# A change to a kernel

A Trainium2 kernel in raw Bass. Each change is traced through the code before it is run; then its result is given, and at the end why.

## The kernel

This version passes the check below.

~~~python
from contextlib import ExitStack
import concourse.bass as bass
from concourse import mybir
P = 128
F32 = mybir.dt.float32
F32R = mybir.dt.float32r
BF16 = mybir.dt.bfloat16
ALU = mybir.AluOpType
ACT = mybir.ActivationFunctionType
AX_X = mybir.AxisListType.X
LN_EPS = 1e-5
INT8_MAX = 127.0
SCALE_FLOOR = 1e-12
ROUND = 12582912.0
PARTS = 4
GROUP_AT = dict(stats=0, rstd=0, shift=1, norm=2, turn=3, move=6, hidden=7, relu=8, sums=8, gates=9,
                sigmoid=11, gated=10, high=12, low=13, mid=7, tap0=9, tap2=10)
MIX_AT = ((11, 15, 19), (11, 15, 19), (11, 15, 19), (12, 14, 15))
ITEM_AT = dict(stats=1, rstd=2, centre=1, keep=3, scale=3, round=3, turn=5, ints=5, product=7, out=9,
               fin=13)
GROUP_AT_LAST = dict(stats=0, rstd=0, shift=0, norm=1, turn=4, move=4, hidden=5, relu=8, sums=6,
                     gates=9, sigmoid=11, gated=11, high=11, low=12, mid=8, tap0=10, tap2=11)
ITEM_AT_NEXT_TO_LAST = dict(stats=1, rstd=2, centre=1, keep=3, scale=3, round=4, turn=5, ints=6,
                            product=9, out=9, fin=12)
ITEM_AT_LAST = dict(stats=1, rstd=2, centre=3, keep=4, scale=3, round=4, turn=5, ints=7, product=6,
                    out=12, fin=7)
FIN_ON_DVE = 10
TXT_AT = dict(stats=0, rstd=4, shift=4, norm=7, turn=10, move=9, hidden=11, relu=11, uv=9, gates=12,
              sigmoid=14)
RHS_AT = dict(round=11, turn=17, out=21)
WARM_FIRST = 5
WARM_FROM = 8
WARM_LAST = (1, 1, 1, 2, 2, 0, 2, 5, 7, 0, 2, 1, 1, 1)
def early_fusion_kernel(nc, x, ws, wt, txt, par, rhs, out, B, HI, T, D, ND, GH, R):
    CB = D // P
    KC = CB * ND
    L = HI + T
    PAIR = 2 * P
    HALVES = HI // PAIR
    GROUPS = B * HALVES
    ITEMS_PER_B = HALVES + 1
    ITEMS = B * ITEMS_PER_B
    TB = B * T
    assert HALVES == 2 and CB == 2 and KC == CB * PARTS == 8 and ND == 2 * (KC // PARTS) and GH + 2 * R == P
    C_WCAT = 0
    C_CONV = C_WCAT + CB * P
    C_OUTB = C_CONV + CB * 3
    C_B1 = C_OUTB + CB
    C_B2 = C_B1 + 1
    C_W2 = C_B2 + 1
    C_OUTW = C_W2 + R
    PAR = C_OUTW + D
    def item(j):
        b, i = divmod(j, ITEMS_PER_B)
        return b, i, (2 if i < HALVES else 1), (P if i < HALVES else T)
    LAST = ITEMS - ITEMS_PER_B
    def item_tick(j):
        b, i = divmod(j, ITEMS_PER_B)
        return KC * HALVES * (b + 1) + MIX_AT[b][i]
    def item_at(j):
        b, _ = divmod(j, ITEMS_PER_B)
        return ITEM_AT if b < B - 2 else ITEM_AT_NEXT_TO_LAST if b < B - 1 else ITEM_AT_LAST
    TICKS = max(item_tick(j) + max(item_at(j).values()) for j in range(ITEMS)) + 1
    def groups(tick, stage):
        return [g for g in range(GROUPS)
                if KC * (g + 1) + (GROUP_AT if g < GROUPS - 1 else GROUP_AT_LAST)[stage] == tick]
    def items(tick, stage):
        return [j for j in range(ITEMS) if item_tick(j) + item_at(j)[stage] == tick]
    def mixers(tick):
        return [j for j in range(ITEMS) if item_tick(j) == tick]
    PER = KC // PARTS
    RANGES = [(0, PAIR - 1), (PAIR - 1, L)]
    GLOB_RANGES = [(0, PAIR), (PAIR, L)]
    with ExitStack() as ctx:
        def sb(name, shape, dt=F32):
            return ctx.enter_context(nc.sbuf_tensor(name, shape, dt))
        def sem(name):
            return ctx.enter_context(nc.semaphore(name))
        x_sb = sb("x_sb", [P, GROUPS, KC, PAIR])
        ws_sb = sb("ws_sb", [P, CB, D])
        wt_sb = sb("wt_sb", [P, ND, D])
        w_tok = sb("w_tok", [P, KC, D])
        txt_sb = sb("txt_sb", [T, B, D])
        par_sb = sb("par_sb", [P, PAR])
        rhs_sb = sb("rhs_sb", [P, CB, D])
        ident = sb("ident", [P, P])
        ones = sb("ones", [P, PAIR])
        warm = sb("warm", [P, 1])
        exponent = sb("exponent", [P, 8])
        stats1 = sb("stats1", [P, GROUPS * 2 + B, 6])
        mv1 = sb("mv1", [P, GROUPS * 2 + B, 2])
        rstd1 = sb("rstd1", [P, GROUPS * 2 + B])
        shift1 = sb("shift1", [P, GROUPS * 2 + B])
        xn = sb("xn", [P, 2, 2, D])
        xn_txt = sb("xn_txt", [T, B, D])
        xnT = sb("xnT", [P, CB, B, L + 2])
        convT = sb("convT", [P, 2, CB, L])
        hid = sb("hid", [GH, 2, PAIR])
        gate = sb("gate", [R, 2, PAIR])
        us = sb("us", [R, 2, PAIR])
        us_txt = sb("us_txt", [R, 2, T])
        hid_txt = sb("hid_txt", [GH, TB])
        gate_txt = sb("gate_txt", [R, TB])
        u_txt = sb("u_txt", [P, TB])
        v_txt = sb("v_txt", [P, TB])
        csum = sb("csum", [P, 2, L])
        glob = sb("glob", [R, 2, L])
        glob3 = sb("glob3", [3 * R, 2, L], F32R)
        outw3 = sb("outw3", [3 * R, D], F32R)
        stats2 = sb("stats2", [P, ITEMS, 2, 6])
        mv2 = sb("mv2", [P, ITEMS, 2, 2])
        rstd2 = sb("rstd2", [P, ITEMS, 2])
        nmean2 = sb("nmean2", [P, ITEMS, 2])
        amax = sb("amax", [P, ITEMS, 2])
        lscale = sb("lscale", [P, ITEMS, 2])
        qmul = sb("qmul", [P, ITEMS, 2])
        xc = sb("xc", [P, 4, 2, D])
        v = sb("v", [P, 2, 2, D])
        qT = sb("qT", [P, 2, CB, PAIR], BF16)
        h2 = sb("h2", [P, 4, 2, D])
        tmp = sb("tmp", [P, 2, 2, D])
        fin = sb("fin", [P, 4, 2, D])
        rmax = sb("rmax", [P, CB])
        rscale = sb("rscale", [P, CB])
        rinv = sb("rinv", [P, CB])
        vr = sb("vr", [P, CB, D])
        rdiag = sb("rdiag", [P, CB, P])
        qrhs = sb("qrhs", [P, CB, D], BF16)
        rs_row = sb("rs_row", [P, D])
        def bank(name):
            return ctx.enter_context(nc.psum_tensor(name, [P, 512], F32))
        h_ps = [bank(f"h_ps{n}") for n in range(4)]
        xt_ps = bank("xt_ps")
        uvg_ps = bank("uvg_ps")
        qt_ps = bank("qt_ps")
        acc_ps = bank("acc_ps")
        def h_of(g):
            return h_ps[g % 4][:, :].rearrange("p (t c) -> p t c", t=2)
        def h_item(j):
            b, i, _, _ = item(j)
            if i == HALVES and b == B - 2:
                return h_of(HALVES * b)
            if i == HALVES and b == B - 1:
                return h_of(HALVES * b - 1)
            return h_of(HALVES * b + min(i, HALVES - 1))
        def wait_fin(eng, j):
            if j < FIN_ON_DVE:
                eng.wait_ge(fin_pool, j + 1)
            else:
                eng.wait_ge(fin_dve, j - FIN_ON_DVE + 1)
        xt_v = xt_ps[:, :].rearrange("p (c t) -> p c t", c=CB)
        qt_v = qt_ps[:, :].rearrange("p (c t) -> p c t", c=CB)
        acc_v = acc_ps[:, :].rearrange("p (t c) -> p t c", t=2)
        wcat = par_sb[:, C_WCAT:C_CONV].rearrange("p (c m) -> p c m", c=CB)
        conv = par_sb[:, C_CONV:C_OUTB].rearrange("p (c k) -> p c k", c=CB)
        outb = par_sb[:, C_OUTB:C_B1]
        b1 = par_sb[0:GH, C_B1:C_B1 + 1]
        b2 = par_sb[0:R, C_B2:C_B2 + 1]
        w2 = par_sb[0:GH, C_W2:C_OUTW]
        outw = par_sb[0:R, C_OUTW:PAR]
        HID, URO, VRO = slice(0, GH), slice(GH, GH + R), slice(GH + R, P)
        LOADS = [PARTS, 2] + [1] * (GROUPS - 2)
        x_loaded = [[sem(f"x_loaded{g}_{n}") for n in range(LOADS[g])] for g in range(GROUPS)]
        ws_loaded = [sem(f"ws_loaded{c}") for c in range(CB)]
        wt_loaded = [sem(f"wt_loaded{n}") for n in range(2)]
        warm_done = sem("warm_done")
        txt_loaded = sem("txt_loaded")
        par_loaded = sem("par_loaded")
        rhs_loaded = sem("rhs_loaded")
        out_stored = [sem(f"out_stored{n}") for n in range(4)]
        ident_zero = sem("ident_zero")
        ident_ready = sem("ident_ready")
        ones_ready = sem("ones_ready")
        edges_ready = sem("edges_ready")
        exponent_ready = sem("exponent_ready")
        w_tok_ready = sem("w_tok_ready")
        dve_step = sem("dve_step")
        pool_step = sem("pool_step")
        txt_var = sem("txt_var")
        txt_rstd = sem("txt_rstd")
        txt_shift = sem("txt_shift")
        txt_normed = sem("txt_normed")
        txt_turned = sem("txt_turned")
        txt_xnT = sem("txt_xnT")
        txt_uvg = sem("txt_uvg")
        txt_hid = sem("txt_hid")
        txt_uv = sem("txt_uv")
        txt_gate_ps = sem("txt_gate_ps")
        txt_gate = sem("txt_gate")
        rhs_rounded = sem("rhs_rounded")
        rhs_turned = sem("rhs_turned")
        rhs_ready = sem("rhs_ready")
        tok_done = sem("tok_done")
        var1_ready = sem("var1_ready")
        rstd1_ready = sem("rstd1_ready")
        shift1_ready = sem("shift1_ready")
        xn_ready = sem("xn_ready")
        xt_done = sem("xt_done")
        xnT_ready = sem("xnT_ready")
        uvg_done = sem("uvg_done")
        hid_ready = sem("hid_ready")
        us_ready = sem("us_ready")
        us_txt_ready = sem("us_txt_ready")
        gate_done = sem("gate_done")
        gate_ready = sem("gate_ready")
        glob_ready = sem("glob_ready")
        glob_high = sem("glob_high")
        glob_low = sem("glob_low")
        outw_high = sem("outw_high")
        conv_start = sem("conv_start")
        conv_tap0 = sem("conv_tap0")
        conv_ready = sem("conv_ready")
        mix_done = sem("mix_done")
        var2_ready = sem("var2_ready")
        rstd2_ready = sem("rstd2_ready")
        nmean2_ready = sem("nmean2_ready")
        xc_ready = sem("xc_ready")
        qmul_ready = sem("qmul_ready")
        v_ready = sem("v_ready")
        qt_done = sem("qt_done")
        qT_ready = sem("qT_ready")
        acc_done = sem("acc_done")
        acc_read = sem("acc_read")
        h2_ready = sem("h2_ready")
        fin_pool = sem("fin_pool")
        fin_dve = sem("fin_dve")
        block = ctx.enter_context(nc.Block())
        @block.sync
        def _(sp):
            def load_x(g, n):
                k = slice(n * KC // LOADS[g], (n + 1) * KC // LOADS[g])
                sp.dma_start(x_sb[:, g, k, :], x[g, :, k, :]).then_inc(x_loaded[g][n], 16)
            sp.dma_start(ws_sb[:, 0, :], ws[:, 0, :]).then_inc(ws_loaded[0], 16)
            load_x(0, 0)
            load_x(0, 1)
            sp.dma_start(ws_sb[:, 1, :], ws[:, 1, :]).then_inc(ws_loaded[1], 16)
            load_x(0, 2)
            load_x(0, 3)
            load_x(1, 0)
            sp.dma_start(txt_sb[:, :, :], txt.rearrange("b t d -> t b d")).then_inc(txt_loaded, 16)
            load_x(1, 1)
            sp.dma_start(par_sb[:, :], par).then_inc(par_loaded, 16)
            sp.dma_start(rhs_sb[:, :, :], rhs).then_inc(rhs_loaded, 16)
            for g in range(2, GROUPS):
                load_x(g, 0)
            for j in range(ITEMS):
                b, i, nt, rows = item(j)
                wait_fin(sp, j)
                src = fin[0:rows, j % 4, 0:nt, :]
                dst = out[b, i * PAIR:i * PAIR + nt * rows, :].rearrange("(t p) c -> p t c", t=nt)
                sp.dma_start(dst, src).then_inc(out_stored[j % 4], 16)
            for n in range(4):
                sp.wait_ge(out_stored[n], 16 * (ITEMS // 4))
        @block.gpsimd
        def _(pool):
            steps = [0]
            def then_wait(ins):
                steps[0] += 1
                ins.then_inc(pool_step, 1)
                pool.wait_ge(pool_step, steps[0])
            nc.gpsimd.memset(ident[:, :], 0.0).then_inc(ident_zero, 1)
            pool.wait_ge(ident_zero, 1)
            nc.gpsimd.affine_select(out=ident[:, :], in_=ident[:, :], compare_op=ALU.not_equal, fill=1.0,
                                    base=0, pattern=[[-1, P]], channel_multiplier=1).then_inc(ident_ready, 1)
            then_wait(nc.gpsimd.memset(exponent[:, :], -0.5))
            def rsqrt(out_ap, var_ap, done):
                then_wait(nc.gpsimd.tensor_scalar(out_ap, var_ap, LN_EPS, None, ALU.add))
                nc.gpsimd.tensor_tensor(out_ap, out_ap, exponent[0:out_ap.shape[0], 0:out_ap.shape[1]],
                                        ALU.pow).then_inc(done, 1)
            def gated(g):
                b, half = divmod(g, HALVES)
                if half == 0 and b >= 2:
                    pool.wait_ge(glob_high, 2 * HALVES * (b - 1))
                    pool.wait_ge(glob_low, HALVES * (b - 1))
                pool.wait_ge(gate_ready, g + 1)
                pool.wait_ge(us_ready, g + 1)
                at = half * PAIR
                nc.gpsimd.tensor_tensor(glob[:, b % 2, at:at + PAIR], gate[:, g % 2, :], us[:, g % 2, :],
                                        ALU.mult).then_inc(glob_ready, 1)
                if half == HALVES - 1:
                    if b == 0:
                        pool.wait_ge(txt_gate, 1)
                    pool.wait_ge(us_txt_ready, b + 1)
                    nc.gpsimd.tensor_tensor(glob[:, b % 2, HI:L], gate_txt[:, b * T:(b + 1) * T],
                                            us_txt[:, b % 2, :], ALU.mult).then_inc(glob_ready, 1)
            for tick in range(TICKS):
                if tick == TXT_AT["rstd"]:
                    pool.wait_ge(txt_var, 1)
                    rsqrt(rstd1[0:T, 2 * GROUPS:2 * GROUPS + B], mv1[0:T, 2 * GROUPS:2 * GROUPS + B, 1], txt_rstd)
                for g in groups(tick, "rstd"):
                    pool.wait_ge(var1_ready, g + 1)
                    rsqrt(rstd1[:, 2 * g:2 * g + 2], mv1[:, 2 * g:2 * g + 2, 1], rstd1_ready)
                for j in items(tick, "rstd"):
                    _, _, nt, rows = item(j)
                    pool.wait_ge(var2_ready, j + 1)
                    rsqrt(rstd2[0:rows, j, 0:nt], mv2[0:rows, j, 0:nt, 1], rstd2_ready)
                for j in items(tick, "round"):
                    _, _, nt, rows = item(j)
                    pool.wait_ge(qmul_ready, j + 1)
                    if j >= 2:
                        pool.wait_ge(qt_done, j - 1)
                    for t in range(nt):
                        last = nc.gpsimd.tensor_scalar(v[0:rows, j % 2, t, :], xc[0:rows, j % 4, t, :],
                                                       qmul[0:rows, j, t:t + 1], ROUND, ALU.mult, ALU.add)
                    last.then_inc(v_ready, 1)
                for g in groups(tick, "gated"):
                    gated(g)
                for j in items(tick, "fin"):
                    if j < FIN_ON_DVE:
                        _, _, nt, rows = item(j)
                        pool.wait_ge(acc_read, j + 1)
                        pool.wait_ge(h2_ready, j + 1)
                        if j >= 4:
                            pool.wait_ge(out_stored[j % 4], 16 * (j // 4))
                        nc.gpsimd.tensor_tensor(fin[0:rows, j % 4, 0:nt, :], tmp[0:rows, j % 2, 0:nt, :],
                                                h2[0:rows, j % 4, 0:nt, :], ALU.add).then_inc(fin_pool, 1)
        @block.scalar
        def _(act):
            for n in range(2):
                act.dma_start(wt_sb[:, n * PER:(n + 1) * PER, :], wt[:, n * PER:(n + 1) * PER, :]).then_inc(wt_loaded[n], 16)
            act.wait_ge(ones_ready, 1)
            nc.scalar.activation(warm[:, :], ones[:, 0:1], ACT.Sigmoid).then_inc(warm_done, 1)
            def txt_norm():
                act.wait_ge(txt_shift, 1)
                act.wait_ge(txt_rstd, 1)
                for b in range(B):
                    n = 2 * GROUPS + b
                    last = nc.scalar.activation(xn_txt[:, b, :], txt_sb[:, b, :], ACT.Identity,
                                                scale=rstd1[0:T, n:n + 1], bias=shift1[0:T, n:n + 1])
                last.then_inc(txt_normed, 1)
            def txt_move():
                act.wait_ge(txt_turned, 1)
                for c, ps in enumerate((xt_ps, qt_ps)):
                    nc.scalar.activation(xnT[:, c, :, 1 + HI:1 + L],
                                         ps[:, 0:TB].rearrange("p (b t) -> p b t", b=B),
                                         ACT.Copy).then_inc(txt_xnT, 1)
            def txt_relu():
                act.wait_ge(txt_uvg, 1)
                act.wait_ge(par_loaded, 16)
                nc.scalar.activation(hid_txt[:, :], uvg_ps[HID, 0:TB], ACT.Relu, bias=b1).then_inc(txt_hid, 1)
            def outw_split():
                act.wait_ge(par_loaded, 16)
                for n in (0, 1):
                    nc.scalar.activation(outw3[n * R:(n + 1) * R, :], outw, ACT.Copy).then_inc(outw_high, 1)
            def txt_sigmoid():
                act.wait_ge(txt_gate_ps, 1)
                nc.scalar.activation(gate_txt[:, :], uvg_ps[0:R, 0:TB], ACT.Sigmoid, bias=b2).then_inc(txt_gate, 1)
            def conv_mid(g):
                b, half = divmod(g, HALVES)
                lo, hi = RANGES[half]
                if b >= 2 and half == 0:
                    act.wait_ge(mix_done, ITEMS_PER_B * (b - 1))
                act.wait_ge(xnT_ready, g + 1)
                if half == HALVES - 1:
                    act.wait_ge(txt_xnT, 2)
                for c in range(CB):
                    nc.scalar.activation(convT[:, b % 2, c, lo:hi], xnT[:, c, b, 1 + lo:1 + hi], ACT.Identity,
                                         scale=conv[:, c, 1:2], bias=outb[:, c:c + 1]).then_inc(conv_start, 1)
            for tick in range(TICKS):
                for g in groups(tick, "move"):
                    b, half = divmod(g, HALVES)
                    act.wait_ge(xt_done, g + 1)
                    nc.scalar.activation(xnT[:, :, b, 1 + half * PAIR:1 + (half + 1) * PAIR], xt_v,
                                         ACT.Copy).then_inc(xnT_ready, 1)
                for g in groups(tick, "relu"):
                    act.wait_ge(uvg_done, g + 1)
                    if g >= 2:
                        act.wait_ge(gate_done, g - 1)
                    nc.scalar.activation(hid[:, g % 2, :], uvg_ps[HID, 0:PAIR], ACT.Relu,
                                         bias=b1).then_inc(hid_ready, 1)
                for g in groups(tick, "sigmoid"):
                    act.wait_ge(gate_done, g + 1)
                    if g >= 2:
                        act.wait_ge(glob_ready, g - 1 + (g - 1) // HALVES)
                    nc.scalar.activation(gate[:, g % 2, :], uvg_ps[0:R, 0:PAIR], ACT.Sigmoid,
                                         bias=b2).then_inc(gate_ready, 1)
                for g in groups(tick, "high"):
                    b, half = divmod(g, HALVES)
                    lo, hi = GLOB_RANGES[half]
                    act.wait_ge(glob_ready, ITEMS_PER_B * b + (ITEMS_PER_B if half == HALVES - 1 else half + 1))
                    if b >= 2:
                        act.wait_ge(mix_done, ITEMS_PER_B * (b - 1))
                    for n in (0, 2):
                        nc.scalar.activation(glob3[n * R:(n + 1) * R, b % 2, lo:hi], glob[:, b % 2, lo:hi],
                                             ACT.Copy).then_inc(glob_high, 1)
                for j in items(tick, "ints"):
                    _, _, nt, rows = item(j)
                    act.wait_ge(qt_done, j + 1)
                    if j >= 2:
                        act.wait_ge(acc_done, j - 1)
                    nc.scalar.activation(qT[:, j % 2, :, 0:nt * rows], qt_v[:, :, 0:nt * rows], ACT.Copy,
                                         bias=-ROUND).then_inc(qT_ready, 1)
                for g in groups(tick, "norm"):
                    act.wait_ge(shift1_ready, g + 1)
                    if g >= 2:
                        act.wait_ge(xt_done, g - 1)
                    for t in range(2):
                        last = nc.scalar.activation(xn[:, g % 2, t, :], h_of(g)[:, t, :], ACT.Identity,
                                                    scale=rstd1[:, 2 * g + t:2 * g + t + 1],
                                                    bias=shift1[:, 2 * g + t:2 * g + t + 1])
                    last.then_inc(xn_ready, 1)
                for j in items(tick, "centre"):
                    _, _, nt, rows = item(j)
                    act.wait_ge(nmean2_ready, j + 1)
                    if j >= 4:
                        act.wait_ge(v_ready, j - 3)
                    for t in range(nt):
                        last = nc.scalar.activation(xc[0:rows, j % 4, t, :], h_item(j)[0:rows, t, :],
                                                    ACT.Identity, bias=nmean2[0:rows, j, t:t + 1])
                    last.then_inc(xc_ready, 1)
                for j in items(tick, "keep"):
                    _, _, nt, rows = item(j)
                    act.wait_ge(nmean2_ready, j + 1)
                    if j >= 4:
                        wait_fin(act, j - 4)
                    nc.scalar.activation(h2[0:rows, j % 4, 0:nt, :], h_item(j)[0:rows, 0:nt, :],
                                         ACT.Copy).then_inc(h2_ready, 1)
                if tick == TXT_AT["norm"]:
                    txt_norm()
                if tick == TXT_AT["move"]:
                    txt_move()
                if tick == TXT_AT["relu"]:
                    txt_relu()
                if tick == TXT_AT["sigmoid"]:
                    txt_sigmoid()
                    outw_split()
                for g in groups(tick, "mid"):
                    conv_mid(g)
        @block.vector
        def _(dve):
            steps = [0]
            def then_wait(ins):
                steps[0] += 1
                ins.then_inc(dve_step, 1)
                dve.wait_ge(dve_step, steps[0])
            nc.vector.memset(ones[:, :], 1.0).then_inc(ones_ready, 1)
            nc.vector.memset(xnT[:, :, :, 0:1], 0.0)
            nc.vector.memset(xnT[:, :, :, L + 1:L + 2], 0.0).then_inc(edges_ready, 1)
            for kc in range(KC):
                c, d = divmod(kc, ND)
                if d == 0:
                    dve.wait_ge(ws_loaded[c], 16)
                if c == 0 and d % PER == 0:
                    dve.wait_ge(wt_loaded[d // PER], 16)
                nc.vector.tensor_tensor(w_tok[:, kc, :], ws_sb[:, c, :], wt_sb[:, d, :],
                                        ALU.mult).then_inc(w_tok_ready, 1)
            def statistics(stats, mv, src, nt, rows, done):
                for t in range(nt):
                    last = nc.vector.bn_stats(stats[0:rows, t, :], src(t))
                then_wait(last)
                for t in range(nt):
                    last = nc.vector.bn_aggr(mv[0:rows, t, :], stats[0:rows, t, :])
                last.then_inc(done, 1)
            TX = 2 * GROUPS
            def txt_stats():
                dve.wait_ge(txt_loaded, 16)
                statistics(stats1[:, TX:TX + B, :], mv1[:, TX:TX + B, :], lambda b: txt_sb[:, b, :], B, T, txt_var)
            def txt_shifts():
                dve.wait_ge(txt_rstd, 1)
                nc.vector.scalar_tensor_tensor(out=shift1[0:T, TX:TX + B], in0=mv1[0:T, TX:TX + B, 0], scalar=-1.0,
                                               in1=rstd1[0:T, TX:TX + B], op0=ALU.mult,
                                               op1=ALU.mult).then_inc(txt_shift, 1)
            def rhs_round():
                dve.wait_ge(rhs_loaded, 16)
                then_wait(nc.vector.tensor_reduce(rmax[:, :], rhs_sb[:, :, :], AX_X, ALU.max,
                                                  apply_absolute_value=True))
                then_wait(nc.vector.tensor_scalar(rscale[:, :], rmax[:, :], SCALE_FLOOR, 1.0 / INT8_MAX,
                                                  ALU.max, ALU.mult))
                then_wait(nc.vector.reciprocal(rinv[:, :], rscale[:, :]))
                dve.wait_ge(ident_ready, 1)
                for c in range(CB):
                    nc.vector.tensor_scalar(vr[:, c, :], rhs_sb[:, c, :], rinv[:, c:c + 1], ROUND, ALU.mult, ALU.add)
                    last = nc.vector.tensor_scalar(rdiag[:, c, :], ident[:, :], rscale[:, c:c + 1], None, ALU.mult)
                last.then_inc(rhs_rounded, 1)
            def outw_low():
                dve.wait_ge(outw_high, 2)
                nc.vector.tensor_tensor(outw3[2 * R:3 * R, :], outw, outw3[0:R, :].bitcast(F32), ALU.subtract)
            def txt_uv_out():
                dve.wait_ge(txt_uvg, 1)
                nc.vector.tensor_copy(u_txt[VRO, :], uvg_ps[URO, 0:TB])
                nc.vector.tensor_copy(v_txt[VRO, :], uvg_ps[VRO, 0:TB]).then_inc(txt_uv, 1)
            def rhs_out():
                dve.wait_ge(rhs_turned, 1)
                nc.vector.tensor_scalar(qrhs[:, :, :], qt_v, -ROUND, None, ALU.add)
                nc.vector.tensor_scalar(rs_row[:, :], acc_ps[:, 0:D], 1.0 / INT8_MAX, None,
                                        ALU.mult).then_inc(rhs_ready, 1)
            def scan(b, start, n, vsrc):
                first = csum[VRO, b % 2, start - 1:start] if start else 0.0
                then_wait(nc.vector.tensor_tensor_scan(csum[VRO, b % 2, start:start + n], ones[VRO, 0:n], vsrc,
                                                       first, ALU.mult, ALU.add))
            def conv_tap(g, tap):
                b, half = divmod(g, HALVES)
                lo, hi = RANGES[half]
                for c in range(CB):
                    if tap == 0:
                        dve.wait_ge(conv_start, CB * g + c + 1)
                    else:
                        dve.wait_ge(conv_tap0, CB * g + c + 1)
                    nc.vector.scalar_tensor_tensor(
                        out=convT[:, b % 2, c, lo:hi], in0=xnT[:, c, b, lo + tap:hi + tap],
                        scalar=conv[:, c, tap:tap + 1], in1=convT[:, b % 2, c, lo:hi],
                        op0=ALU.mult, op1=ALU.add).then_inc(conv_tap0 if tap == 0 else conv_ready, 1)
            for tick in range(TICKS):
                for g in groups(tick, "stats"):
                    dve.wait_ge(tok_done, g + 1)
                    statistics(stats1[:, 2 * g:2 * g + 2, :], mv1[:, 2 * g:2 * g + 2, :],
                               lambda t: h_of(g)[:, t, :], 2, P, var1_ready)
                for j in items(tick, "stats"):
                    _, _, nt, rows = item(j)
                    dve.wait_ge(mix_done, j + 1)
                    statistics(stats2[:, j, :, :], mv2[:, j, :, :], lambda t: h_item(j)[0:rows, t, :], nt, rows,
                               var2_ready)
                    dve.wait_ge(var2_ready, j + 1)
                    nc.vector.tensor_scalar(nmean2[0:rows, j, 0:nt], mv2[0:rows, j, 0:nt, 0], -1.0, None,
                                            ALU.mult).then_inc(nmean2_ready, 1)
                for g in groups(tick, "low"):
                    b, half = divmod(g, HALVES)
                    lo, hi = GLOB_RANGES[half]
                    if g == 0:
                        outw_low()
                    dve.wait_ge(glob_high, 2 * g + 1)
                    nc.vector.tensor_tensor(glob3[R:2 * R, b % 2, lo:hi], glob[:, b % 2, lo:hi],
                                            glob3[0:R, b % 2, lo:hi].bitcast(F32), ALU.subtract).then_inc(glob_low, 1)
                for g in groups(tick, "shift"):
                    dve.wait_ge(rstd1_ready, g + 1)
                    nc.vector.scalar_tensor_tensor(out=shift1[:, 2 * g:2 * g + 2],
                                                   in0=mv1[:, 2 * g:2 * g + 2, 0], scalar=-1.0,
                                                   in1=rstd1[:, 2 * g:2 * g + 2], op0=ALU.mult,
                                                   op1=ALU.mult).then_inc(shift1_ready, 1)
                for j in items(tick, "scale"):
                    _, _, nt, rows = item(j)
                    a, ls, qm, rs = (z[0:rows, j, 0:nt] for z in (amax, lscale, qmul, rstd2))
                    dve.wait_ge(xc_ready, j + 1)
                    then_wait(nc.vector.tensor_reduce(a, xc[0:rows, j % 4, 0:nt, :], AX_X, ALU.max,
                                                      apply_absolute_value=True))
                    dve.wait_ge(rstd2_ready, j + 1)
                    for t in range(nt):
                        last = nc.vector.tensor_scalar(ls[:, t:t + 1], a[:, t:t + 1], rs[:, t:t + 1], SCALE_FLOOR,
                                                       ALU.mult, ALU.max)
                    then_wait(last)
                    then_wait(nc.vector.reciprocal(a, ls))
                    nc.vector.scalar_tensor_tensor(out=qm, in0=a, scalar=INT8_MAX, in1=rs, op0=ALU.mult,
                                                   op1=ALU.mult).then_inc(qmul_ready, 1)
                for g in groups(tick, "sums"):
                    b, half = divmod(g, HALVES)
                    dve.wait_ge(uvg_done, g + 1)
                    scan(b, half * PAIR, PAIR, uvg_ps[VRO, 0:PAIR])
                    if g >= 2:
                        dve.wait_ge(glob_ready, g - 1 + (g - 1) // HALVES)
                    nc.vector.tensor_tensor(us[:, g % 2, :], uvg_ps[URO, 0:PAIR],
                                            csum[VRO, b % 2, half * PAIR:(half + 1) * PAIR],
                                            ALU.mult).then_inc(us_ready, 1)
                    if half == HALVES - 1:
                        scan(b, HI, T, v_txt[VRO, b * T:(b + 1) * T])
                        nc.vector.tensor_tensor(us_txt[:, b % 2, :], u_txt[VRO, b * T:(b + 1) * T],
                                                csum[VRO, b % 2, HI:L], ALU.mult).then_inc(us_txt_ready, 1)
                for j in items(tick, "out"):
                    _, _, nt, rows = item(j)
                    dve.wait_ge(acc_done, j + 1)
                    if j >= 2:
                        wait_fin(dve, j - 2)
                    for t in range(nt):
                        last = nc.vector.scalar_tensor_tensor(out=tmp[0:rows, j % 2, t, :],
                                                              in0=acc_v[0:rows, t, :],
                                                              scalar=lscale[0:rows, j, t:t + 1],
                                                              in1=rs_row[0:rows, :], op0=ALU.mult, op1=ALU.mult)
                    last.then_inc(acc_read, 1)
                    if j >= FIN_ON_DVE:
                        dve.wait_ge(acc_read, j + 1)
                        dve.wait_ge(h2_ready, j + 1)
                        dve.wait_ge(out_stored[j % 4], 16 * (j // 4))
                        nc.vector.tensor_tensor(fin[0:rows, j % 4, 0:nt, :], tmp[0:rows, j % 2, 0:nt, :],
                                                h2[0:rows, j % 4, 0:nt, :], ALU.add).then_inc(fin_dve, 1)
                for g in groups(tick, "tap0"):
                    conv_tap(g, 0)
                for g in groups(tick, "tap2"):
                    conv_tap(g, 2)
                if tick == TXT_AT["stats"]:
                    txt_stats()
                if tick == TXT_AT["shift"]:
                    txt_shifts()
                if tick == TXT_AT["uv"]:
                    txt_uv_out()
                if tick == RHS_AT["round"]:
                    rhs_round()
                if tick == RHS_AT["out"]:
                    rhs_out()
        @block.tensor
        def _(pe):
            def tok(g, kc):
                if kc * LOADS[g] % KC == 0:
                    pe.wait_ge(x_loaded[g][kc * LOADS[g] // KC], 16)
                if g == 0:
                    pe.wait_ge(w_tok_ready, kc + 1)
                if g >= 4 and kc == 0:
                    b, half = divmod(g - 4, HALVES)
                    pe.wait_ge(h2_ready, ITEMS_PER_B * b + (half + 1 if half < HALVES - 1 else half + 2))
                for t in range(2):
                    last = nc.tensor.matmul(h_of(g)[:, t, :], x_sb[:, g, kc, t * P:(t + 1) * P], w_tok[:, kc, :],
                                            start=(kc == 0 and t == 0), stop=(kc == KC - 1), skip_group_check=True)
                if kc == KC - 1:
                    last.then_inc(tok_done, 1)
            def txt_turn():
                pe.wait_ge(ident_ready, 1)
                pe.wait_ge(txt_normed, 1)
                for c, ps in enumerate((xt_ps, qt_ps)):
                    for b in range(B):
                        last = nc.tensor.transpose(ps[:, b * T:(b + 1) * T], xn_txt[:, b, c * P:(c + 1) * P],
                                                   ident[0:T, 0:T])
                last.then_inc(txt_turned, 1)
            def txt_hidden():
                pe.wait_ge(par_loaded, 16)
                pe.wait_ge(txt_xnT, 2)
                for c in range(CB):
                    last = nc.tensor.matmul(uvg_ps[:, 0:TB].rearrange("p (b t) -> p b t", b=B), wcat[:, c, :],
                                            xnT[:, c, :, 1 + HI:1 + L], start=(c == 0), stop=(c == CB - 1))
                last.then_inc(txt_uvg, 1)
            def txt_gates():
                pe.wait_ge(txt_hid, 1)
                nc.tensor.matmul(uvg_ps[0:R, 0:TB], w2, hid_txt[:, :], start=True, stop=True).then_inc(txt_gate_ps, 1)
            def rhs_turn():
                pe.wait_ge(rhs_rounded, 1)
                pe.wait_ge(txt_xnT, 2)
                for ci in range(CB):
                    for co in range(CB):
                        nc.tensor.transpose(qt_v[:, ci, co * P:(co + 1) * P], vr[:, co, ci * P:(ci + 1) * P],
                                            ident[:, :])
                for co in range(CB):
                    last = nc.tensor.matmul(acc_ps[:, co * P:(co + 1) * P], ones[:, 0:P], rdiag[:, co, :],
                                            start=True, stop=True)
                last.then_inc(rhs_turned, 1)
            def turn(g):
                pe.wait_ge(xn_ready, g + 1)
                if g >= 1:
                    pe.wait_ge(xnT_ready, g)
                for c in range(CB):
                    for t in range(2):
                        last = nc.tensor.transpose(xt_v[:, c, t * P:(t + 1) * P],
                                                   xn[:, g % 2, t, c * P:(c + 1) * P], ident[:, :])
                last.then_inc(xt_done, 1)
            def hidden(g):
                b, half = divmod(g, HALVES)
                pe.wait_ge(xnT_ready, g + 1)
                if g == 0:
                    pe.wait_ge(txt_uv, 1)
                    pe.wait_ge(txt_gate, 1)
                else:
                    pe.wait_ge(us_ready, g)
                    pe.wait_ge(gate_ready, g)
                for c in range(CB):
                    last = nc.tensor.matmul(uvg_ps[:, 0:PAIR], wcat[:, c, :],
                                            xnT[:, c, b, 1 + half * PAIR:1 + (half + 1) * PAIR],
                                            start=(c == 0), stop=(c == CB - 1))
                last.then_inc(uvg_done, 1)
            def gates(g):
                pe.wait_ge(hid_ready, g + 1)
                nc.tensor.matmul(uvg_ps[0:R, 0:PAIR], w2, hid[:, g % 2, :], start=True,
                                 stop=True).then_inc(gate_done, 1)
            def mix(j):
                b, i, nt, rows = item(j)
                pe.wait_ge(conv_ready, CB * HALVES * (b + 1))
                pe.wait_ge(glob_high, 2 * (HALVES * b + min(i + 1, HALVES)))
                pe.wait_ge(glob_low, HALVES * b + min(i + 1, HALVES))
                if i == HALVES:
                    pe.wait_ge(h2_ready, j if b < B - 2 else j - 1 if b < B - 1 else LAST - 1)
                    nc.tensor.matmul(h_item(j)[0:rows, 0, :], ident[0:T, 0:T], txt_sb[:, b, :], start=True,
                                     stop=False, skip_group_check=True)
                for t in range(nt):
                    at = i * PAIR + t * P
                    for c in range(CB):
                        nc.tensor.matmul(h_item(j)[0:rows, t, c * P:(c + 1) * P], convT[:, b % 2, c, at:at + rows],
                                         ident[:, :], start=False, stop=False, is_transpose=True,
                                         skip_group_check=True)
                    last = nc.tensor.matmul(h_item(j)[0:rows, t, :], glob3[:, b % 2, at:at + rows], outw3[:, :],
                                            start=False, stop=True, skip_group_check=True)
                last.then_inc(mix_done, 1)
            def q_turn(j):
                _, _, nt, rows = item(j)
                pe.wait_ge(v_ready, j + 1)
                if j == 0:
                    pe.wait_ge(rhs_ready, 1)
                else:
                    pe.wait_ge(qT_ready, j)
                for c in range(CB):
                    for t in range(nt):
                        last = nc.tensor.transpose(qt_v[:, c, t * P:t * P + rows],
                                                   v[0:rows, j % 2, t, c * P:(c + 1) * P], ident[0:rows, 0:rows])
                last.then_inc(qt_done, 1)
            def ffn(j):
                _, _, nt, rows = item(j)
                pe.wait_ge(qT_ready, j + 1)
                if j >= 1:
                    pe.wait_ge(acc_read, j)
                for t in range(nt):
                    for c in range(CB):
                        last = nc.tensor.matmul(acc_v[0:rows, t, :], qT[:, j % 2, c, t * P:t * P + rows],
                                                qrhs[:, c, :], start=(t == 0 and c == 0), stop=(c == CB - 1),
                                                skip_group_check=True)
                last.then_inc(acc_done, 1)
            def keep_warm(out_ap, n):
                for _ in range(n):
                    nc.tensor.matmul(out_ap, ones[:, 0:P], ones[:, 0:P], start=True, stop=True)
            pe.wait_ge(ones_ready, 1)
            keep_warm(acc_ps[:, 0:P], WARM_FIRST)
            for tick in range(TICKS):
                s, kc = divmod(tick, KC)
                if s < GROUPS:
                    tok(s, kc)
                n = tick - KC * GROUPS - WARM_FROM
                if 0 <= n < len(WARM_LAST) and WARM_LAST[n]:
                    pe.wait_ge(xnT_ready, GROUPS)
                    keep_warm(xt_ps[:, 0:P], WARM_LAST[n])
                if tick == TXT_AT["turn"]:
                    txt_turn()
                if tick == TXT_AT["hidden"]:
                    txt_hidden()
                if tick == TXT_AT["gates"]:
                    txt_gates()
                if tick == RHS_AT["turn"]:
                    rhs_turn()
                for g in groups(tick, "turn"):
                    turn(g)
                for g in groups(tick, "hidden"):
                    hidden(g)
                for g in groups(tick, "gates"):
                    gates(g)
                for j in items(tick, "product"):
                    ffn(j)
                for j in items(tick, "turn"):
                    q_turn(j)
                for j in mixers(tick):
                    mix(j)
def kernel(x, txt, L0_tok_weight, L0_tok_weighted_sum, L0_attn_gate_w1, L0_attn_gate_b1, L0_attn_gate_w2,
           L0_attn_gate_b2, L0_attn_U_w, L0_attn_V_w, L0_attn_conv_w, L0_attn_out_w, L0_attn_out_b, L0_ffn_rhs):
    import numpy as np
    import concourse.bacc as bacc
    from concourse.bass_utils import run_bass_kernel_spmd
    f = lambda a: np.ascontiguousarray(a)
    x, txt = f(x), f(txt)
    B, HI, I, ND = x.shape
    T, D = txt.shape[1:]
    GH, R = L0_attn_gate_w2.shape
    G, CB = B * HI // 256, I // P
    xl = f(x.reshape(G, 256, CB, P, ND).transpose(0, 3, 2, 4, 1).reshape(G, P, CB * ND, 256))
    def by_block(a):
        return f(a.reshape(a.shape[0] // P, P, -1).transpose(1, 0, 2))
    wcat = np.concatenate([f(L0_attn_gate_w1), f(L0_attn_U_w), f(L0_attn_V_w)], axis=1)
    cols = [by_block(wcat).reshape(P, -1), by_block(f(L0_attn_conv_w)).reshape(P, -1),
            by_block(f(L0_attn_out_b)[:, None]).reshape(P, -1)]
    for a in (f(L0_attn_gate_b1)[:, None], f(L0_attn_gate_b2)[:, None], f(L0_attn_gate_w2), f(L0_attn_out_w)):
        rows = np.zeros((P, a.shape[1]), a.dtype)
        rows[:a.shape[0]] = a
        cols.append(rows)
    arrays = {
        "x": xl,
        "ws": by_block(f(f(L0_tok_weighted_sum).T)),
        "wt": f(np.broadcast_to(f(L0_tok_weight).T[None], (P, ND, D))),
        "txt": txt,
        "par": f(np.concatenate(cols, axis=1)),
        "rhs": by_block(f(f(L0_ffn_rhs).T)),
    }
    nc = bacc.Bacc("TRN2", target_bir_lowering=False, num_devices=1)
    args = [nc.dram_tensor(f"{n}_dram", a.shape, mybir.dt.from_np(a.dtype), kind="ExternalInput").ap()
            for n, a in arrays.items()]
    out = nc.dram_tensor("out_dram", (B, HI + T, D), F32, kind="ExternalOutput").ap()
    early_fusion_kernel(nc, *args, out, B, HI, T, D, ND, GH, R)
    r = run_bass_kernel_spmd(nc, [{f"{n}_dram": a for n, a in arrays.items()}], core_ids=[0])
    return r.results[0]["out_dram"]
~~~

## The check

Each version is built for the chip and then run in the instruction-level simulator with its race detector on. The run must end, and the outputs must be finite and agree with the reference within bounds. A version can fail by a data race, a semaphore race, a deadlock, NaN or inf, wrong values, a read of memory that it has not written, or a refusal by the build. The simulator fills memory that was never written with NaN and refuses most reads of bytes that still belong to an earlier tile.

## Change 1, to the kernel above

~~~diff
--- before.py
+++ after.py
@@ -12,7 +12,6 @@
 INT8_MAX = 127.0
 SCALE_FLOOR = 1e-12
 ROUND = 12582912.0
-PARTS = 4
 GROUP_AT = dict(stats=0, rstd=0, shift=1, norm=2, turn=3, move=6, hidden=7, relu=8, sums=8, gates=9,
                 sigmoid=11, gated=10, high=12, low=13, mid=7, tap0=9, tap2=10)
 MIX_AT = ((11, 15, 19), (11, 15, 19), (11, 15, 19), (12, 14, 15))
@@ -28,7 +27,7 @@
 TXT_AT = dict(stats=0, rstd=4, shift=4, norm=7, turn=10, move=9, hidden=11, relu=11, uv=9, gates=12,
               sigmoid=14)
 RHS_AT = dict(round=11, turn=17, out=21)
-WARM_FIRST = 5
+WARM_FIRST = 3
 WARM_FROM = 8
 WARM_LAST = (1, 1, 1, 2, 2, 0, 2, 5, 7, 0, 2, 1, 1, 1)
 def early_fusion_kernel(nc, x, ws, wt, txt, par, rhs, out, B, HI, T, D, ND, GH, R):
@@ -41,7 +40,7 @@
     ITEMS_PER_B = HALVES + 1
     ITEMS = B * ITEMS_PER_B
     TB = B * T
-    assert HALVES == 2 and CB == 2 and KC == CB * PARTS == 8 and ND == 2 * (KC // PARTS) and GH + 2 * R == P
+    assert HALVES == 2 and CB == 2 and KC == 8 and ND == 4 and GH + 2 * R == P
     C_WCAT = 0
     C_CONV = C_WCAT + CB * P
     C_OUTB = C_CONV + CB * 3
@@ -68,7 +67,6 @@
         return [j for j in range(ITEMS) if item_tick(j) + item_at(j)[stage] == tick]
     def mixers(tick):
         return [j for j in range(ITEMS) if item_tick(j) == tick]
-    PER = KC // PARTS
     RANGES = [(0, PAIR - 1), (PAIR - 1, L)]
     GLOB_RANGES = [(0, PAIR), (PAIR, L)]
     with ExitStack() as ctx:
@@ -78,7 +76,7 @@
             return ctx.enter_context(nc.semaphore(name))
         x_sb = sb("x_sb", [P, GROUPS, KC, PAIR])
         ws_sb = sb("ws_sb", [P, CB, D])
-        wt_sb = sb("wt_sb", [P, ND, D])
+        wt_sb = sb("wt_sb", [1, ND * D])
         w_tok = sb("w_tok", [P, KC, D])
         txt_sb = sb("txt_sb", [T, B, D])
         par_sb = sb("par_sb", [P, PAR])
@@ -159,10 +157,11 @@
         w2 = par_sb[0:GH, C_W2:C_OUTW]
         outw = par_sb[0:R, C_OUTW:PAR]
         HID, URO, VRO = slice(0, GH), slice(GH, GH + R), slice(GH + R, P)
-        LOADS = [PARTS, 2] + [1] * (GROUPS - 2)
-        x_loaded = [[sem(f"x_loaded{g}_{n}") for n in range(LOADS[g])] for g in range(GROUPS)]
+        LOADS = [(0, 1, 2, 4, 6, KC), (0, KC // 2, KC)] + [(0, KC)] * (GROUPS - 2)
+        x_loaded = [[sem(f"x_loaded{g}_{n}") for n in range(len(LOADS[g]) - 1)] for g in range(GROUPS)]
         ws_loaded = [sem(f"ws_loaded{c}") for c in range(CB)]
-        wt_loaded = [sem(f"wt_loaded{n}") for n in range(2)]
+        wt_loaded = sem("wt_loaded")
+        wt_spread = sem("wt_spread")
         warm_done = sem("warm_done")
         txt_loaded = sem("txt_loaded")
         par_loaded = sem("par_loaded")
@@ -224,25 +223,24 @@
         h2_ready = sem("h2_ready")
         fin_pool = sem("fin_pool")
         fin_dve = sem("fin_dve")
+        def load_x(eng, g, n):
+            k = slice(LOADS[g][n], LOADS[g][n + 1])
+            eng.dma_start(x_sb[:, g, k, :], x[g, :, k, :]).then_inc(x_loaded[g][n], 16)
+        wt_ps = (xt_ps, uvg_ps)
         block = ctx.enter_context(nc.Block())
         @block.sync
         def _(sp):
-            def load_x(g, n):
-                k = slice(n * KC // LOADS[g], (n + 1) * KC // LOADS[g])
-                sp.dma_start(x_sb[:, g, k, :], x[g, :, k, :]).then_inc(x_loaded[g][n], 16)
-            sp.dma_start(ws_sb[:, 0, :], ws[:, 0, :]).then_inc(ws_loaded[0], 16)
-            load_x(0, 0)
-            load_x(0, 1)
-            sp.dma_start(ws_sb[:, 1, :], ws[:, 1, :]).then_inc(ws_loaded[1], 16)
-            load_x(0, 2)
-            load_x(0, 3)
-            load_x(1, 0)
+            sp.dma_start(wt_sb[:, :], wt).then_inc(wt_loaded, 16)
+            load_x(sp, 0, 0)
+            load_x(sp, 0, 2)
+            load_x(sp, 0, 4)
+            load_x(sp, 1, 0)
             sp.dma_start(txt_sb[:, :, :], txt.rearrange("b t d -> t b d")).then_inc(txt_loaded, 16)
-            load_x(1, 1)
+            load_x(sp, 1, 1)
             sp.dma_start(par_sb[:, :], par).then_inc(par_loaded, 16)
             sp.dma_start(rhs_sb[:, :, :], rhs).then_inc(rhs_loaded, 16)
             for g in range(2, GROUPS):
-                load_x(g, 0)
+                load_x(sp, g, 0)
             for j in range(ITEMS):
                 b, i, nt, rows = item(j)
                 wait_fin(sp, j)
@@ -316,8 +314,10 @@
                                                 h2[0:rows, j % 4, 0:nt, :], ALU.add).then_inc(fin_pool, 1)
         @block.scalar
         def _(act):
-            for n in range(2):
-                act.dma_start(wt_sb[:, n * PER:(n + 1) * PER, :], wt[:, n * PER:(n + 1) * PER, :]).then_inc(wt_loaded[n], 16)
+            act.dma_start(ws_sb[:, 0, :], ws[:, 0, :]).then_inc(ws_loaded[0], 16)
+            load_x(act, 0, 1)
+            load_x(act, 0, 3)
+            act.dma_start(ws_sb[:, 1, :], ws[:, 1, :]).then_inc(ws_loaded[1], 16)
             act.wait_ge(ones_ready, 1)
             nc.scalar.activation(warm[:, :], ones[:, 0:1], ACT.Sigmoid).then_inc(warm_done, 1)
             def txt_norm():
@@ -440,10 +440,10 @@
                 c, d = divmod(kc, ND)
                 if d == 0:
                     dve.wait_ge(ws_loaded[c], 16)
-                if c == 0 and d % PER == 0:
-                    dve.wait_ge(wt_loaded[d // PER], 16)
-                nc.vector.tensor_tensor(w_tok[:, kc, :], ws_sb[:, c, :], wt_sb[:, d, :],
-                                        ALU.mult).then_inc(w_tok_ready, 1)
+                if c == 0:
+                    dve.wait_ge(wt_spread, d + 1)
+                nc.vector.tensor_tensor(w_tok[:, kc, :], ws_sb[:, c, :],
+                                        wt_ps[d // 2][:, d % 2 * D:(d % 2 + 1) * D], ALU.mult).then_inc(w_tok_ready, 1)
             def statistics(stats, mv, src, nt, rows, done):
                 for t in range(nt):
                     last = nc.vector.bn_stats(stats[0:rows, t, :], src(t))
@@ -588,8 +588,8 @@
         @block.tensor
         def _(pe):
             def tok(g, kc):
-                if kc * LOADS[g] % KC == 0:
-                    pe.wait_ge(x_loaded[g][kc * LOADS[g] // KC], 16)
+                if kc in LOADS[g]:
+                    pe.wait_ge(x_loaded[g][LOADS[g].index(kc)], 16)
                 if g == 0:
                     pe.wait_ge(w_tok_ready, kc + 1)
                 if g >= 4 and kc == 0:
@@ -702,6 +702,10 @@
                     nc.tensor.matmul(out_ap, ones[:, 0:P], ones[:, 0:P], start=True, stop=True)
             pe.wait_ge(ones_ready, 1)
             keep_warm(acc_ps[:, 0:P], WARM_FIRST)
+            pe.wait_ge(wt_loaded, 16)
+            for d in range(ND):
+                nc.tensor.matmul(wt_ps[d // 2][:, d % 2 * D:(d % 2 + 1) * D], ones[0:1, 0:P],
+                                 wt_sb[:, d * D:(d + 1) * D], start=True, stop=True).then_inc(wt_spread, 1)
             for tick in range(TICKS):
                 s, kc = divmod(tick, KC)
                 if s < GROUPS:
@@ -754,7 +758,7 @@
     arrays = {
         "x": xl,
         "ws": by_block(f(f(L0_tok_weighted_sum).T)),
-        "wt": f(np.broadcast_to(f(L0_tok_weight).T[None], (P, ND, D))),
+        "wt": f(f(L0_tok_weight).T).reshape(1, ND * D),
         "txt": txt,
         "par": f(np.concatenate(cols, axis=1)),
         "rhs": by_block(f(f(L0_ffn_rhs).T)),
~~~

### Trace

1. Hunks of the diff.
- `PARTS` is deleted, and `WARM_FIRST` goes from 5 to 3. The assert now names KC == 8 and ND == 4. `PER` is deleted.
- `wt_sb` changes from [128, 4, 256] to [1, 1024].
- `LOADS` becomes boundary tuples, so `x_loaded[0]` has 5 semaphores, `x_loaded[1]` has 2 and the others have 1. `wt_loaded` becomes one semaphore, and `wt_spread` is new.
- `load_x(eng, g, n)` moves out of the SP block. `wt_ps = (xt_ps, uvg_ps)` is new.
- SP loads wt, x0 pieces 0, 2, 4, then x1, txt and the rest. ACT loads ws block 0, x0 pieces 1 and 3, then ws block 1.
- DVE builds `w_tok` with a PSUM operand. PE gets four matmuls that spread wt over the partitions.
- `tok` picks its wait by `kc in LOADS[g]`. The host passes wt as (1, 1024).

2. Do deleted names survive? `PARTS` was read in the old assert, in `PER` and in the old `LOADS`. `PER` was read in the ACT load loop and the DVE wait. All of those lines are replaced. The single `wt_loaded` is used without an index by SP and PE. No stale name remains.

3. Are all x pieces loaded once and awaited? For g=0 the tuple is (0,1,2,4,6,8). SP issues n=0 (kc 0), n=2 (kc 2-3) and n=4 (kc 6-7); ACT issues n=1 (kc 1) and n=3 (kc 4-5). `tok(0, 0)` waits on index 0, kc=1 on 1, kc=2 on 2, kc=3 on none (piece 2 covers it), kc=4 on 3, kc=6 on 4. kc never reaches 8, so the index stays in range. For g=1, kc=0 and kc=4 wait on 0 and 1. For g=7, kc=0 waits on 0. Each semaphore receives one DMA's 16, so no two transfers can fill one wait.

4. ws: block 0 increments `ws_loaded[0]`, which DVE awaits at kc=0; block 1 is awaited at kc=4. ACT issues these loads before `act.wait_ge(ones_ready, 1)`, and DVE sets that by its first memset without waiting on ACT. No cycle there.

5. Are the wt shapes and operands legal? The DMA is [1,1024] to [1,1024]. The matmul has stationary `ones[0:1, 0:P]` (K=1, M=128) and moving `wt_sb[:, d*256:(d+1)*256]` (K=1, N=256), both fp32 starting at partition 0. The output is 128 by 256 fp32, half of a 2 KiB bank. PE waits on `ones_ready` and on `wt_loaded` at 16 first. The result is wt repeated on every partition, since the single product is with 1.0. The DVE multiply has one SBUF input and one PSUM input, which is within the one-PSUM-input limit.

6. Accumulation bits: d=0 and d=1 both use `start=True, stop=True` into `xt_ps`. The second start clears the bank's bits, but each group is a single matmul, and clearing leaves the data. Columns 0:256 keep their values.

7. Does the `wt_spread` count match? PE increments once per matmul, and MATMULs complete in program order. DVE waits 1, 2, 3, 4 for d=0..3. For kc=4..7 there is no new wait, but the same queue already passed 4. Values are complete at each read of those columns.

8. Does a bank conflict exist? d=0 fills `xt_ps` columns 0:256 and d=1 fills `xt_ps` columns 256:512; d=2 and d=3 do the same in `uvg_ps`. The PE loop has no wait between its matmuls. DVE, at kc=0, has `dve.wait_ge(wt_spread, d + 1)` with d=0, so it may begin `tensor_tensor(... wt_ps[0][:, 0:256] ...)` as soon as the first matmul has finished. At that point PE may be writing d=1 into the other half of the same bank, on all four quadrants. The columns differ, but the bank and quadrants are the same. The Trainium skill's PSUM page states that a TensorE write and a VectorE read in one bank and quadrant collide even at disjoint columns, and that hardware does not arbitrate.

9. Could something else order the pair? DVE also waits on `ws_loaded[0]`, a DMA independent of PE's second matmul. PE's `pe.wait_ge(wt_loaded, 16)` precedes all four matmuls and says nothing about DVE. No semaphore makes d=1 follow the DVE read, and value 1 does not imply that d=1 is complete; only value 2 would. Thus the pair is unordered in both directions. The overlap is also plausible in time: if ws has landed, the read starts exactly when d=1 streams. If ws lands late, all four matmuls may be done first, but that is luck of timing.

10. The second bank: kc=2 waits for value 3 and reads `uvg_ps` columns 0:256, while d=3 writes columns 256:512 there. The same pattern repeats.

11. Does the remaining code depend on such sharing? `gates` writes `uvg_ps[0:R]` while DVE may read URO and VRO, starting at GH. The glob3 slices at R, 2R and the sum GH + 2R = 128 fit R=32, GH=64; with those values the partitions lie in different quadrants. Elsewhere, `tok`, `turn`, `ffn` and `mix` signal after the last matmul into a bank, and the reader starts from that. Those patterns keep engines out of one bank and quadrant, unlike the new one.

12. Later reuse of the banks: `txt_turn` writes `xt_ps` at tick 10 and `txt_hidden` writes `uvg_ps` at tick 11. PE has by then passed `pe.wait_ge(w_tok_ready, 8)` at tick 7, and each count comes with the completed DVE multiply. So the reads of wt in PSUM are finished before the overwrite. The early `keep_warm` uses `acc_ps`, which is untouched by this change.

13. Deadlock: PE waits for wt, DVE waits for PE and ws, and PE's `tok` waits for DVE. The four spreads precede `tok`, so the chain runs forward and ends.

14. Weighing: loads, shapes, values and later reuse hold. The unclosed place is the per-half wait: DVE reads half a bank while PE is free to write the other half. The forecast is a race in the form of a PSUM bank conflict, first at `xt_ps` between spread d=1 and the multiply for kc=0. The residual doubt is whether the detector compares exact bytes only, or whether the ws load delays DVE past all four matmuls.

Verdict before the run: it fails with a data race (chance of passing: 30 in 100).

### Result

The version failed with a data race.

~~~text
PsumBankConflict: PSUM bank conflict (core 0): DVE READ(xt_ps) and the earlier PE WRITE(xt_ps) both use PSUM bank 4, partitions 0-31, and nothing orders them: the earlier instruction is PE instruction #5 and engine DVE is only synchronized with PE instructions through #4.
Prior Instruction I-1089 :  PE Matmult out=[dt.float32@xt_ps_set+256:[[512, 128], [1, 256]]] in=[dt.float32@wt_sb_set+256:[[1024, 1], [1, 256]], dt.float32@ones_set:[[256, 1], [1, 128]]] start_tensor_calc=True stop_tensor_calc=True tile_size=(32, 128) tile_position=(0, 0)  update:S[wt_spread]++1
Current Instruction I-589 : DVE TensorTensor wait:S[wt_spread]>=1 out=[dt.float32@w_tok_set:[[2048, 128], [1, 256]]] in=[dt.float32@ws_sb_set:[[512, 128], [1, 256]], dt.float32@xt_ps_set:[[512, 128], [1, 256]]] op=AluOpType.mult  update:S[w_tok_ready]++1
~~~

## Trying a fix

Steps 8 and 9 found it: PE instruction #5, the spread into `xt_ps` from +256, is unordered with the DVE read waiting for `wt_spread` >= 1, which covers PE only through #4. Both touch bank 4. Step 10's `uvg_ps` wait needs the same whole-bank count.

~~~diff
--- before.py
+++ after.py
@@ -442,5 +442,5 @@
                     dve.wait_ge(ws_loaded[c], 16)
                 if c == 0:
-                    dve.wait_ge(wt_spread, d + 1)
+                    dve.wait_ge(wt_spread, 2 * (d // 2 + 1))
                 nc.vector.tensor_tensor(w_tok[:, kc, :], ws_sb[:, c, :],
                                         wt_ps[d // 2][:, d % 2 * D:(d % 2 + 1) * D], ALU.mult).then_inc(w_tok_ready, 1)
~~~

The four waits become 2, 2, 4 and 4, so both writes to a bank finish before DVE reads it, while PE may still fill the other bank. All four increments precede `tok`, so no cycle arises and later increments are ordered after those counted. Bank reuse still follows `w_tok_ready` at 8. What remains is a hidden second fault, perhaps in the one-row matmul or the regrouped loads; a pass is likely. Chance of passing: 91 in 100.

The patched version passed the check.

The run confirms that the whole-bank waits satisfy the check, in both `xt_ps` and `uvg_ps`; the patched version was not run on a chip. The patch cures the fault and keeps the spread through PSUM. It gives up the overlap of the multiply at kc=0 with spread d=1, and at kc=2 with d=3, which was the conflict itself. No run tested the `uvg_ps` wait alone. The printed code shows no other place to mend.

## Why change 1 failed

The rule comes from the Trainium skill's PSUM page: a TensorE write and a VectorE read in one bank and quadrant collide even at disjoint columns, without arbitration. The earlier kernel read `wt_sb` from SBUF here, so the pair did not exist.

A run on a chip could go wrong: the page measures wrong read data and status 1004 on overlap. Not run.

The trace in hindsight. Step 8 decided it, with step 9 closing the possible orderings. Step 11 rests on a guess, "R=32, GH=64", since those sizes are not printed; the verdict does not depend on it. The result settles both doubts of step 14: for this PE write and DVE read in PSUM the checker compares by bank and partitions, not exact bytes, and the load of ws does not order the pair. The second pair, `uvg_ps` in step 10, was not reported; the patched version orders it as well, since d=2 and d=3 now wait for a count of 4.

To carry over. When several matmuls fill parts of one PSUM bank and a consumer on another engine waits per part, check that every write into that bank and quadrant is ordered before the read, by the wait, or after it, by a wait of the writer, whichever columns it touches.
